# A change to a kernel

A Trainium2 kernel in Tile for eight cores. Each change is traced through the code before it is run; then its result is given, and at the end why.

## The inputs

From the reference program:

~~~python
kernel_name = 'mk_conv_seq_d2_conv_nhwc256_c2f12c'
~~~

The reference program's inputs, by name, type and shape, before any split over the cores:

~~~text
x: bfloat16 [4, 64, 64, 256]
L0_conv_Wf: bfloat16 [256, 32]
L0_conv_bf: bfloat16 [32]
L0_conv_Wg: bfloat16 [256, 32]
L0_conv_bg: bfloat16 [32]
L0_conv_Wh: bfloat16 [256, 128]
L0_conv_bh: bfloat16 [128]
L0_conv_Wo: bfloat16 [128, 256]
L0_conv_bo: bfloat16 [256]
L1_conv_Wq: bfloat16 [256, 256]
L1_conv_Wk: bfloat16 [256, 256]
L1_conv_Wv1: bfloat16 [256, 256]
L1_conv_Wv2: bfloat16 [256, 256]
L1_conv_Wo: bfloat16 [256, 256]
L1_conv_ln_agg_g: bfloat16 [256]
L1_conv_ln_agg_b: bfloat16 [256]
L1_conv_W1: bfloat16 [256, 512]
L1_conv_b1: bfloat16 [512]
L1_conv_W2: bfloat16 [512, 256]
L1_conv_b2: bfloat16 [256]
L1_conv_ln_out_g: bfloat16 [256]
L1_conv_ln_out_b: bfloat16 [256]
~~~

## The kernel

This version passes the check below.

~~~python
import numpy as np
from concourse import bass, mybir
from concourse.libnrt import PhysicalAddress, get_dma_mask_from_physical, logical_to_physical_core_id
from concourse.kernels.custom_comms.operand import DstId, remote_transfer
BF = mybir.dt.bfloat16
F32 = mybir.dt.float32
ALU = mybir.AluOpType
ACTF = mybir.ActivationFunctionType
POOL = mybir.EngineType.Pool
SP = mybir.EngineType.SP
PEE = mybir.EngineType.PE
ACTE = mybir.EngineType.Activation
DVEE = mybir.EngineType.DVE
def input_shard_spec():
    return {"x": (("core_a", "core_b"), None, None, None)}
def _xfer(dst_phys, mask, sem, src, dst):
    pa = PhysicalAddress.from_phys(dst_phys)
    return remote_transfer(
        dst_ids=[DstId(rid=pa.rid, pnc=pa.pnc)], dma_engine_mask=mask, remote_sem=sem.sem, src=src, dst=dst
    )
def _exchange(tc, cc, sem, pairs):
    per = 16 // len(pairs)
    for arm in tc.SwitchCoreId([POOL], n=128):
        me = arm.pa.phys
        free = get_dma_mask_from_physical(me, me ^ 1)
        eng = [e for e in range(16) if free >> e & 1]
        ts = []
        for k, (src, dst) in enumerate(pairs):
            mask = sum(1 << e for e in eng[k * per:(k + 1) * per])
            ts.append(_xfer(me ^ 1, mask, sem, src, dst))
        cc.remote_dma_fused(ts)
    return per * len(pairs)
def _gather_out(tc, cc, sem, src, dst_of_rank, store, acquire):
    for arm in tc.SwitchCoreId([POOL, SP], n=512):
        me = arm.pa.phys
        r = arm.logical % 8
        if r == 0:
            cc.wait_inc(sem, 7 * 8, acquire=acquire)
            store()
            continue
        root = logical_to_physical_core_id(arm.logical - r, arm.node_id_4, trn_type="TRN2")
        free = get_dma_mask_from_physical(me, root)
        eng = [e for e in range(16) if free >> e & 1][:8]
        cc.remote_dma_fused([_xfer(root, sum(1 << e for e in eng), sem, src, dst_of_rank(r))])
def kernel(tc, ins, outs):
    nc = tc.nc
    V, S, G, T = nc.vector, nc.scalar, nc.gpsimd, nc.tensor
    out = outs[0]
    pid = nc.sync.partition_id()
    h = pid % 2
    NP = 8
    stage = [nc.dram_tensor(f"stage{t}", [256, 2, 4, 256], BF) for t in range(NP)]
    from contextlib import ExitStack
    st = ExitStack()
    wp = st.enter_context(tc.sbuf_pool(name="w", bufs=1))
    bigp = st.enter_context(tc.sbuf_pool(name="big", bufs=1))
    sc = ExitStack()
    scp = sc.enter_context(tc.sbuf_pool(name="sc", bufs=1))
    l0 = ExitStack()
    lp = l0.enter_context(tc.sbuf_pool(name="l0", bufs=1, side="right"))
    pp = l0.enter_context(tc.sbuf_pool(name="pp", bufs=4, side="right"))
    xlp = l0.enter_context(tc.sbuf_pool(name="xl", bufs=1, side="right"))
    x = ins["x"]
    xsb = [xlp.tile([128, 16, 256], BF, name=f"xsb{rh}") for rh in range(2)]
    offs = [h * 32, 32 - h * 32]
    for rh in range(2):
        for ch in range(2):
            src = x[0, bass.ds(offs[rh], 32), bass.ds(offs[ch], 32), :].rearrange("(t r) c d -> r c t d", r=2)
            for r in range(2):
                p0 = r * 64 + ch * 32
                nc.sync.dma_start(out=xsb[rh][p0:p0 + 32, :, :], in_=src[r])
    def load(name, shape, src, dt=BF, eng=None):
        t = wp.tile(shape, dt, name=name)
        (eng or nc.gpsimd).dma_start(out=t[:], in_=src)
        return t
    def w3(k):
        return ins[k][:, :].rearrange("(a p) d -> p a d", p=128)
    def col(k):
        return ins[k][:].rearrange("(a p) -> p a", p=128)
    def row(k):
        return ins[k][:].rearrange("(o d) -> o d", o=1)
    identd = nc.inline_tensor(np.eye(128, dtype=np.float32), name="identd")
    identf = load("identf", [128, 128], identd[:, :], dt=F32)
    wf1 = load("wf1", [128, 2, 32], w3("L0_conv_Wf"))
    wg1 = load("wg1", [128, 2, 32], w3("L0_conv_Wg"))
    bfr = load("bfr", [1, 32], row("L0_conv_bf"))
    bgr = load("bgr", [1, 32], row("L0_conv_bg"))
    wh = load("wh", [128, 2, 128], w3("L0_conv_Wh"))
    wo0 = load("wo0", [128, 256], ins["L0_conv_Wo"][:, :])
    bh = load("bh", [128, 1], ins["L0_conv_bh"][:].rearrange("(d o) -> d o", o=1))
    bo = load("bo", [128, 2], col("L0_conv_bo"))
    wq = load("wq", [128, 2, 256], w3("L1_conv_Wq"))
    wk = load("wk", [128, 2, 256], w3("L1_conv_Wk"))
    wv1 = load("wv1", [128, 2, 256], w3("L1_conv_Wv1"))
    wv2 = load("wv2", [128, 2, 256], w3("L1_conv_Wv2"))
    wo1 = load("wo1", [128, 2, 256], w3("L1_conv_Wo"))
    w1 = load("w1", [128, 2, 512], w3("L1_conv_W1"))
    w2 = load("w2", [128, 4, 256], w3("L1_conv_W2"))
    b1 = load("b1", [128, 4], col("L1_conv_b1"))
    g1 = load("g1", [128, 2], col("L1_conv_ln_agg_g"))
    bb1 = load("bb1", [128, 2], col("L1_conv_ln_agg_b"))
    bb1r = load("bb1r", [1, 256], row("L1_conv_ln_agg_b"))
    b2r = load("b2r", [1, 256], row("L1_conv_b2"))
    g2b = load("g2b", [128, 256], row("L1_conv_ln_out_g").to_broadcast([128, 256]))
    b2b = load("b2b", [128, 256], row("L1_conv_ln_out_b").to_broadcast([128, 256]))
    ms = ExitStack()
    ms.enter_context(tc.manual_schedule(engines={PEE, ACTE, DVEE, POOL}))
    ident = wp.tile([128, 128], BF, name="ident")
    V.tensor_copy(ident[:], identf[:])
    wf = wp.tile([128, 2, 4, 32], BF, name="wf")
    wg = wp.tile([128, 2, 4, 32], BF, name="wg")
    V.tensor_copy(wf[:], wf1[:].unsqueeze(2).to_broadcast([128, 2, 4, 32]))
    V.tensor_copy(wg[:], wg1[:].unsqueeze(2).to_broadcast([128, 2, 4, 32]))
    bff = wp.tile([128, 1], F32, name="bff")
    bgf = wp.tile([128, 1], F32, name="bgf")
    ones_row = wp.tile([1, 128], BF, name="ones_row")
    V.memset(ones_row[:], 1.0)
    epst = wp.tile([128, 1], F32, name="epst")
    G.memset(epst[:], 1e-5)
    b1f = wp.tile([128, 4], F32, name="b1f")
    bop = wp.tile([128, 2], F32, name="bop")
    brow = wp.tile([1, 256], BF, name="brow")
    dg1 = wp.tile([128, 2, 256], BF, name="dg1")
    idc = wp.tile([128, 2, 256], BF, name="idc")
    w1g = wp.tile([128, 2, 512], BF, name="w1g")
    wo1c = wp.tile([128, 2, 256], BF, name="wo1c")
    w2c = wp.tile([128, 4, 256], BF, name="w2c")
    def setup_idc():
        V.memset(idc[:], -1.0 / 256.0)
        for a in range(2):
            V.tensor_scalar_add(out=idc[:, a, a * 128:(a + 1) * 128], in0=identf[:], scalar1=-1.0 / 256.0)
    def setup_g():
        for a in range(2):
            V.tensor_scalar_mul(out=dg1[:, a, :], in0=idc[:, a, :], scalar1=g1f[:, a:a + 1])
            V.tensor_scalar_mul(out=w1g[:, a, :], in0=w1[:, a, :], scalar1=g1f[:, a:a + 1])
    def setup_brow():
        V.tensor_copy(g1f[:], g1[:])
        bsum = wp.tile([1, 256], F32, name="bsum")
        V.tensor_add(out=bsum[:], in0=b2r[:], in1=bb1r[:])
        bs1 = wp.tile([1, 1], F32, name="bs1")
        V.reduce_sum(out=bs1[:], in_=bsum[:], axis=mybir.AxisListType.X)
        V.tensor_scalar_mul(out=bs1[:], in0=bs1[:], scalar1=1.0 / 256.0)
        V.tensor_scalar_sub(out=brow[:], in0=bsum[:], scalar1=bs1[:])
    def centre(src, dst, n, sm):
        def f1():
            V.reduce_sum(out=sm[:], in_=src[:], axis=mybir.AxisListType.X)
            V.tensor_scalar_mul(out=sm[:], in0=sm[:], scalar1=1.0 / 256.0)
        def f2():
            for k in range(n):
                V.tensor_scalar_sub(out=dst[:, k, :], in0=src[:, k, :], scalar1=sm[:, k:k + 1])
        return [f1, f2]
    g1f = wp.tile([128, 2], F32, name="g1f")
    sm2 = wp.tile([128, 2], F32, name="sm2")
    sm4 = wp.tile([128, 4], F32, name="sm4")
    setup_parts = [setup_idc, setup_brow, setup_g] + centre(wo1, wo1c, 2, sm2) + centre(w2, w2c, 4, sm4)
    Xo = [scp.tile([128, 2, 8, 64], BF, name=f"Xo{q}") for q in range(4)]
    Xt = [scp.tile([128, 2, 8, 64], BF, name=f"Xt{q}") for q in range(4)]
    Xc = bigp.tile([128, 2, 32, 2, 64], BF, name="Xc")
    Xco = bigp.tile([128, 2, 32, 2, 32], BF, name="Xco")
    qT = scp.tile([128, 2, 32, 64], BF, name="qT")
    kT = scp.tile([128, 2, 64, 64], BF, name="kT")
    Bt = bigp.tile([128, 32, 256], BF, name="Bt")
    cc = st.enter_context(
        tc.collective(
            replica_groups=[list(range(8))],
            shared_outs=[t[:] for t in Xt] + [r[:, :, :, :] for r in stage],
            sems=4 + NP,
        )
    )
    xT = lp.tile([128, 2, 4096], BF, name="xT")
    Fr = lp.tile([128, 4096], BF, name="Fr")
    Gr = lp.tile([128, 2048], BF, name="Gr")
    Vt = lp.tile([128, 32, 130], BF, name="Vt")
    V.memset(Vt[:, :, 128:130], 1.0)
    QB = scp.tile([128, 2, 64, 4, 32], BF, name="QB")
    G.memset(QB[:], 0.0)
    def late_bias():
        ptmp = xtile()
        for a in range(2):
            T.matmul(ptmp[:, a:a + 1], lhsT=wo0[:, a * 128:(a + 1) * 128], rhs=bh[:], start=True, stop=True)
        V.tensor_add(out=bop[:], in0=ptmp[:, 0:2], in1=bo[:])
        ptmp2 = xtile()
        for f in range(4):
            for a in range(2):
                T.matmul(ptmp2[:, f:f + 1], lhsT=w1[:, a, f * 128:(f + 1) * 128], rhs=bb1[:, a:a + 1], start=a == 0, stop=a == 1)
        V.tensor_add(out=b1f[:], in0=ptmp2[:, 0:4], in1=b1[:])
    def unit(u):
        c0 = u * 512
        def tr():
            pt = xtile(BF, 1024)
            for a in range(2):
                for k in range(4):
                    t = u * 4 + k
                    T.transpose(pt[:, a * 512 + k * 128:a * 512 + (k + 1) * 128], xsb[t // 16][:, t % 16, a * 128:(a + 1) * 128], ident[:])
            (S.copy if u == 1 else V.tensor_copy)(xT[:, :, c0:c0 + 512], pt[:].rearrange("p (a c) -> p a c", a=2))
        def fg(w, dst):
            def f():
                pf = xtile()
                for a in range(2):
                    T.matmul(pf[:], lhsT=w[:, a].rearrange("p r d -> p (r d)"), rhs=xT[:, a, c0:c0 + 512], start=a == 0, stop=a == 1)
                if dst is Fr:
                    V.tensor_scalar_add(out=dst[:, c0:c0 + 512], in0=pf[:], scalar1=bff[:])
                else:
                    V.tensor_scalar(out=dst[:, c0:c0 + 512], in0=pf[:], scalar1=bgf[:], scalar2=0.25, op0=ALU.add, op1=ALU.mult)
            return f
        def v():
            pv = xtile()
            for k in range(4):
                d = c0 + k * 128
                for a in range(2):
                    T.matmul(pv[:, k * 128:(k + 1) * 128], lhsT=xT[:, a, d:d + 128], rhs=wh[:, a, :], start=a == 0, stop=a == 1)
            (S.copy if u < 2 else V.tensor_copy)(Vt[:, u * 4:u * 4 + 4, 0:128], pv[:].rearrange("p (k v) -> p k v", k=4))
        gs = [fg(wg, Gr)] if u < 4 else []
        return [tr, fg(wf, Fr)] + gs + [v]
    psX = l0.enter_context(tc.psum_pool(name="psX", bufs=2))
    psS = l0.enter_context(tc.psum_pool(name="psS", bufs=2))
    psO = l0.enter_context(tc.psum_pool(name="psO", bufs=1))
    def xtile(dt=F32, n=512):
        return psX.tile([128, n], dt, name="xb")
    def proj_qk(w, dst, q, g):
        def f():
            pq = xtile()
            for a in range(2):
                T.matmul(pq[:], lhsT=w[:, a, g * 128:(g + 1) * 128], rhs=Xo[q][:, a].rearrange("p r c -> p (r c)"), start=a == 0, stop=a == 1)
            V.tensor_copy(dst[:, g, q * 8:q * 8 + 8, :].rearrange("p r c -> p (r c)"), pq[:])
        return f
    def spread_q(q, g):
        def f():
            for hh in range(4):
                sl = slice(32 * hh, 32 * hh + 32)
                cp = G.tensor_copy
                if q == 3:
                    cp = (S.copy, S.copy, V.tensor_copy, G.tensor_copy)[hh]
                cp(QB[sl, g, :, hh, q * 8:q * 8 + 8], qT[sl, g, q * 8:q * 8 + 8, :].rearrange("p i l -> p l i"))
        return f
    def proj_b(q, m):
        def f():
            pb = xtile()
            for j in range(2):
                for a in range(2):
                    r = m * 4 + j * 2
                    T.matmul(pb[:, j * 256:(j + 1) * 256], lhsT=Xo[q][:, a, r:r + 2, :].rearrange("p r c -> p (r c)"), rhs=wv1[:, a, :], start=a == 0, stop=a == 1)
            r0 = q * 8 + m * 4
            for k in range(2):
                for rep in range(2):
                    (S.copy if q == 3 else V.tensor_copy)(Bt[64 * rep:64 * rep + 64, r0 + k:r0 + k + 3:2, :], pb[64 * k:64 * k + 64, :].rearrange("p (j d) -> p j d", j=2))
        return f
    def proj_k_other(q, g):
        def f():
            pk = xtile()
            r0 = 32 + q * 8
            for a in range(2):
                T.matmul(pk[:], lhsT=wk[:, a, g * 128:(g + 1) * 128], rhs=Xc[:, a, :, :, r0:r0 + 8].rearrange("p j s r -> p r s j"), start=a == 0, stop=a == 1)
            V.tensor_copy(kT[:, g, r0:r0 + 8, :].rearrange("p r c -> p (r c)"), pk[:])
        return f
    def relayout_other(qt):
        for s in range(2):
            for a in range(2):
                V.tensor_copy(Xc[:, a, :, s, 32 + qt * 8:32 + qt * 8 + 8].rearrange("p j r -> p r j"), Xt[qt][:, a, :, (1 - s) * 32:(1 - s) * 32 + 32])
    def relayout_own(dst, q, a, eng):
        eng(dst[:, a, :, :, q * 8:q * 8 + 8].rearrange("p j s r -> p r s j"), Xo[q][:, a].rearrange("p r (s j) -> p r s j", s=2))
    groups = []
    for qt in range(4):
        k = 0
        while k < 32:
            nk = 2
            groups.append((qt, list(range(k, k + nk))))
            k += nk
    stiles = {}
    def emit_S(n):
        qt, gk = groups[n]
        s = psS.tile([128, 2, 512], F32, name="s")
        for i, kt in enumerate(gk):
            T.matmul(s[:, i, :], lhsT=Fr[:, kt * 128:(kt + 1) * 128], rhs=Gr[:, qt * 512:(qt + 1) * 512], start=True, stop=True)
        stiles[n] = s
    ons, onTs = {}, {}
    def normalise_q(qt, o):
        rD = lp.tile([128, 2, 2, 1], F32, name="rD", bufs=2)
        o4 = o[:, :, 0:258].rearrange("p b (c v) -> p b c v", c=2)
        V.reciprocal(rD[:], o4[:, :, :, 128:129])
        on = lp.tile([128, 2, 2, 128], BF, name="on", bufs=2)
        V.tensor_mul(out=on[:], in0=o4[:, :, :, 0:128], in1=rD[:].to_broadcast([128, 2, 2, 128]))
        ons[qt] = on
    def finish_q(qt):
        q0 = qt * 512
        def f1():
            pt = xtile(BF, 512)
            for c in range(4):
                T.transpose(pt[:, c * 128:(c + 1) * 128], ons[qt][:, c // 2, c % 2, :], ident[:])
            onT = lp.tile([128, 512], BF, name="onT", bufs=2)
            V.tensor_copy(onT[:], pt[:])
            onTs[qt] = onT
        def f2(a):
            def f():
                y = xtile()
                T.matmul(y[:], lhsT=wo0[:, a * 128:(a + 1) * 128], rhs=onTs[qt][:], start=True, stop=True)
                V.scalar_tensor_tensor(out=Xo[qt][:, a].rearrange("p r c -> p (r c)"), in0=y[:], scalar=bop[:, a:a + 1], in1=xT[:, a, q0:q0 + 512], op0=ALU.add, op1=ALU.add)
            return f
        def f3():
            n = _exchange(tc, cc, cc.sems[qt], [(Xo[qt][:], Xt[qt][:])])
            cc.wait_inc(cc.sems[qt], n, acquire=[Xt[qt][:]])
            for a in range(2):
                if qt == 3:
                    relayout_own(Xc, qt, a, S.copy)
                else:
                    relayout_own(Xc, qt, a, G.tensor_copy)
                    relayout_own(Xco, qt, a, G.tensor_copy)
        chain = [[f1], [f2(0)], [f2(1), f3]]
        chain += [[proj_qk(wq, qT, qt, g)] for g in range(2)]
        chain += [[proj_qk(wk, kT, qt, g)] for g in range(2)]
        for g in range(2):
            chain[3 + g].append(spread_q(qt, g))
        bs = [proj_b(qt, m) for m in range(2)]
        return chain, bs
    def other_q(qt):
        return [[lambda: relayout_other(qt)]] + [[proj_k_other(qt, g)] for g in range(2)]
    sched = {}
    def at(n, fs):
        sched.setdefault(n, []).extend(fs)
    for u in range(2, 8):
        us = unit(u)
        n0 = (u - 2) * 2
        at(n0, us[:1])
        at(n0 + 1, us[1:])
    at(13, [late_bias])
    for k, f in enumerate(setup_parts):
        at((28, 29, 30, 44, 45, 46, 47)[k], [f])
    for qt in range(3):
        chain, bs = finish_q(qt)
        n0 = 16 * (qt + 1)
        for k, c in enumerate(chain):
            at(n0 + 1 + k, c)
        for k, b in enumerate(bs):
            at(n0 + 9 + k, [b])
        if qt > 0:
            oth = other_q(qt - 1)
            at(n0 + 6, oth[0])
            for k, c in enumerate(oth[1:]):
                at(n0 + 11 + k, c)
    def early_bias():
        pb = xtile()
        for k, r in enumerate((bfr, bgr)):
            rr = wp.tile([1, 4, 32], BF, name=f"brr{k}")
            V.tensor_copy(rr[:], r[:].unsqueeze(1).to_broadcast([1, 4, 32]))
            T.matmul(pb[:, k:k + 1], lhsT=rr[:].rearrange("p a b -> p (a b)"), rhs=ones_row[:, 0:1], start=True, stop=True)
        V.tensor_copy(bff[:], pb[:, 0:1])
        V.tensor_copy(bgf[:], pb[:, 1:2])
    for u in range(2):
        for k, f in enumerate(unit(u)):
            f()
            if u == 0 and k == 0:
                early_bias()
    emit_S(0)
    emit_S(1)
    for n, (qt, gk) in enumerate(groups):
        p = pp.tile([128, 2, 512], BF, name="p")
        S.activation(p[:], stiles.pop(n)[:], ACTF.Exp)
        if n + 2 < len(groups):
            emit_S(n + 2)
        if gk[0] == 0:
            o = psO.tile([128, 2, 512], F32, name="o")
        for i, kt in enumerate(gk):
            for c in range(4):
                T.matmul(o[:, c // 2, (c % 2) * 129:(c % 2) * 129 + 129], lhsT=p[:, i, c * 128:(c + 1) * 128], rhs=Vt[:, kt, 0:129], start=kt == 0 and c % 2 == 0, stop=kt == 31 and c % 2 == 1)
        if gk[-1] == 31:
            normalise_q(qt, o)
        for f in sched.get(n, []):
            f()
    chain, last_b = finish_q(3)
    oth = other_q(2)
    oth[0][0]()
    order = [chain[0], oth[1], chain[1], oth[2], chain[2], chain[3], chain[4], chain[5], chain[6]]
    for c in order:
        for f in c:
            f()
    l0.close()
    mp = st.enter_context(tc.sbuf_pool(name="l1", bufs=1, side="right"))
    yp = st.enter_context(tc.sbuf_pool(name="y", bufs=4, side="right"))
    ps2 = st.enter_context(tc.psum_pool(name="ps2", bufs=2))
    ps1 = st.enter_context(tc.psum_pool(name="ps1", bufs=2))
    psH = st.enter_context(tc.psum_pool(name="psH", bufs=1))
    Ct = mp.tile([128, 32, 256], BF, name="Ct")
    E = mp.tile([128, 2, 2, 64, 32], BF, name="E")
    EBs = [mp.tile([128, 2, 2, 2, 128], BF, name=f"EB{k}") for k in range(3)]
    for eb in EBs:
        G.memset(eb[:], 0.0)
    def one(dt=F32, n=512):
        return ps1.tile([128, n], dt, name="one")
    def proj_b_last(m):
        pb = one()
        for j in range(2):
            for a in range(2):
                r = m * 4 + j * 2
                T.matmul(pb[:, j * 256:(j + 1) * 256], lhsT=Xo[3][:, a, r:r + 2, :].rearrange("p r c -> p (r c)"), rhs=wv1[:, a, :], start=a == 0, stop=a == 1)
        for k in range(2):
            for rep in range(2):
                S.copy(Bt[64 * rep:64 * rep + 64, 24 + m * 4 + k:24 + m * 4 + k + 3:2, :], pb[64 * k:64 * k + 64, :].rearrange("p (j d) -> p j d", j=2))
    def proj_k_last(g):
        pk = one()
        for a in range(2):
            T.matmul(pk[:], lhsT=wk[:, a, g * 128:(g + 1) * 128], rhs=Xc[:, a, :, :, 56:64].rearrange("p j s r -> p r s j"), start=a == 0, stop=a == 1)
        S.copy(kT[:, g, 56:64, :].rearrange("p r c -> p (r c)"), pk[:])
    def proj_c(m, eng):
        pc = one()
        for k in range(2):
            j2 = m * 2 + k
            for a in range(2):
                T.matmul(pc[:, k * 256:(k + 1) * 256], lhsT=Xc[:, a, j2].rearrange("p s l -> p (s l)"), rhs=wv2[:, a, :], start=a == 0, stop=a == 1)
        dst = Ct[:, m * 2:m * 2 + 2, :].rearrange("p i d -> p (i d)")
        if eng == 0:
            V.tensor_copy(dst, pc[:])
        else:
            S.copy(dst, pc[:])
    def scores(g, lb):
        s = ps2.tile([128, 16, 2, 32], F32, name="two")
        for li in range(16):
            l = lb * 16 + li
            T.matmul(s[:, li].rearrange("p s j -> p (s j)"), lhsT=QB[:, g, l].rearrange("p h i -> p (h i)"), rhs=kT[:, g, l, :], start=True, stop=True)
        S.activation(E[:, g, :, lb * 16:lb * 16 + 16, :].rearrange("p s l j -> p l s j"), s[:], ACTF.Exp, scale=float(1.0 / np.sqrt(32.0)))
    ytiles = {}
    pool_pieces = {t: 1 for t in (2, 3, 4, 5, 6, 7, 8, 9, 10, 11, 12, 13)}
    def emit_Y(t, pool=False):
        pcs = [(j2l, ih) for j2l in range(2) for ih in range(2)]
        k = 4 - pool_pieces.get(t, 0)
        for (j2l, ih) in pcs[k:] if pool else pcs[:k]:
            Y = (ypp if pool else yp if t % 3 == 0 else y2p).tile([128, 16, 256], BF, name="Yp" if pool else "Y")
            j2 = t * 2 + j2l
            (G if pool else V).tensor_mul(out=Y[:], in0=Bt[:, ih * 16:ih * 16 + 16, :], in1=Ct[:, j2:j2 + 1, :].to_broadcast([128, 16, 256]))
            ytiles[(t, j2l, ih)] = Y
    Zp = psH.tile([128, 2, 64], F32, name="hbank")
    def zsum(g, lb):
        for li in range(16):
            l = lb * 16 + li
            T.matmul(Zp[:, g], lhsT=ident[:], rhs=E[:, g, :, l, :], start=l == 0, stop=l == 63)
    proj_b_last(0)
    proj_b_last(1)
    relayout_other(3)
    for a in range(2):
        relayout_own(Xco, 3, a, G.tensor_copy)
    scores(0, 0)
    proj_c(0, 0)
    proj_c(1, 0)
    emit_Y(0)
    for g in range(2):
        proj_k_last(g)
    scores(0, 1)
    scores(1, 0)
    scores(1, 1)
    zsum(0, 0)
    zsum(0, 1)
    scores(0, 2)
    scores(0, 3)
    scores(1, 2)
    scores(1, 3)
    for m in range(2, 8):
        proj_c(m, 1)
    for g in range(2):
        for lb in range(2 * (1 - g), 4):
            zsum(g, lb)
    rZ = mp.tile([128, 128], F32, name="rZ")
    V.reciprocal(rZ[:], Zp[:].rearrange("p g j -> p (g j)"))
    rZb = mp.tile([128, 2, 2, 32], BF, name="rZb")
    V.tensor_copy(rZb[:].rearrange("p g s j -> p (g s j)"), rZ[:])
    for m in range(8, 16):
        proj_c(m, 1)
    for g in range(2):
        for s in range(2):
            V.tensor_mul(out=E[:, g, s], in0=E[:, g, s], in1=rZb[:, g, s:s + 1, :].to_broadcast([128, 64, 32]))
    sc.close()
    sp_ = st.enter_context(tc.sbuf_pool(name="sm", bufs=2))
    y2p = st.enter_context(tc.sbuf_pool(name="y2", bufs=5))
    ypp = st.enter_context(tc.sbuf_pool(name="yp", bufs=2))
    eps = 1e-5
    INV = 1.0 / 16.0
    def square(src, ss):
        junk = sp_.tile([128, 256], BF, name="junk")
        S.activation(junk[:], src, ACTF.Square, scale=INV, accum_out=ss)
    def rstd(ss):
        sd = sp_.tile([128, 2], F32, name="sd", bufs=4)
        S.activation(sd[:], ss[:], ACTF.Sqrt, bias=epst[:])
        rs = sp_.tile([128, 2], F32, name="rs", bufs=4)
        V.reciprocal(rs[:], sd[:])
        return rs
    def emit_T(t):
        pt = ps1.tile([128, 2, 2, 128], BF, name="one")
        for j2l in range(2):
            for g in range(2):
                T.transpose(pt[:, j2l, g, :], E[:, g, :, :, t * 2 + j2l].rearrange("p s l -> p (s l)"), ident[:])
        eb = EBs[t % 3]
        for s in range(2):
            ps_ = slice(64 * s, 64 * s + 64)
            S.copy(eb[ps_, :, :, s, :], pt[ps_])
    OTs, hns, hnTs, hss, mss = {}, {}, {}, {}, {}
    hbank = psH.tile([128, 2, 256], F32, name="hbank")
    mbank = psH.tile([128, 2, 256], F32, name="mbank")
    def emit_contr(t):
        PO = ps2.tile([128, 2, 4, 2, 2, 32], F32, name="two")
        eb = EBs[t % 3]
        for j2l in range(2):
            for ih in range(2):
                Y = ytiles.pop((t, j2l, ih))
                for ii in range(16):
                    i = ih * 16 + ii
                    for g in range(2):
                        T.matmul(PO[:, j2l, :, g, :, i].rearrange("p h s -> p s h"), lhsT=Y[:, ii, g * 128:(g + 1) * 128], rhs=eb[:, j2l, g].rearrange("p s (h i) -> p s h i", h=4)[:, :, :, i], start=True, stop=True)
        OT = sp_.tile([128, 2, 2, 64], BF, name="OT")
        for hh in range(4):
            sl = slice(32 * hh, 32 * hh + 32)
            S.copy(OT[sl].rearrange("p g j t -> p j g t"), PO[sl, :, hh].rearrange("p j g s i -> p j g (s i)"))
        OTs[t] = OT
    def emit_Wo(t):
        OT = OTs.pop(t)
        H = hbank[:, t % 2, :]
        for g in range(2):
            T.matmul(H, lhsT=OT[:, g].rearrange("p j t -> p (j t)"), rhs=wo1c[:, g, :], start=g == 0, stop=False)
        for a in range(2):
            T.matmul(H, lhsT=Xco[:, a, t * 2:t * 2 + 2].rearrange("p j s i -> p (j s i)"), rhs=idc[:, a, :], start=False, stop=a == 1)
        if t % 2 == 0:
            hss[t // 2] = sp_.tile([128, 2], F32, name="hss", bufs=4)
        square(H, hss[t // 2][:, t % 2:t % 2 + 1])
    def emit_hn(P):
        rs = rstd(hss.pop(P))
        for k in range(2):
            hn = sp_.tile([128, 256], BF, name="hn", bufs=4)
            S.mul(hn[:], hbank[:, k, :], rs[:, k:k + 1])
            hns[P * 2 + k] = hn
    def emit_hT(t):
        hn = hns.pop(t)
        if t % 2 == 0:
            hnTs[t // 2] = sp_.tile([128, 2, 2, 128], BF, name="hnT", bufs=3)
        hnT = hnTs[t // 2]
        ptr = ps1.tile([128, 2, 128], BF, name="one")
        for a in range(2):
            T.transpose(ptr[:, a, :], hn[:, a * 128:(a + 1) * 128], ident[:])
        S.copy(hnT[:, :, t % 2, :], ptr[:])
    Rs, zs = {}, {}
    def emit_M1(P):
        hnT = hnTs[P]
        R = sp_.tile([128, 4, 256], BF, name="R")
        for fp in range(2):
            m1 = one()
            for k in range(2):
                f = fp * 2 + k
                for a in range(2):
                    T.matmul(m1[:, k * 256:(k + 1) * 256], lhsT=w1g[:, a, f * 128:(f + 1) * 128], rhs=hnT[:, a].rearrange("p a b -> p (a b)"), start=a == 0, stop=a == 1)
            for k in range(2):
                f = fp * 2 + k
                S.activation(R[:, f, :], m1[:, k * 256:(k + 1) * 256], ACTF.Relu, bias=b1f[:, f:f + 1])
        Rs[P] = R
    def emit_M2(t):
        P, k = t // 2, t % 2
        R, hnT = Rs[P], hnTs[P]
        M = mbank[:, t % 2, :]
        for f in range(4):
            T.matmul(M, lhsT=R[:, f, k * 128:(k + 1) * 128], rhs=w2c[:, f, :], start=f == 0, stop=False)
        T.matmul(M, lhsT=ones_row[:], rhs=brow[:], start=False, stop=False)
        for a in range(2):
            T.matmul(M, lhsT=hnT[:, a, k, :], rhs=dg1[:, a, :], start=False, stop=a == 1)
        if k == 0:
            mss[P] = sp_.tile([128, 2], F32, name="mss", bufs=4)
        square(M, mss[P][:, k:k + 1])
    def emit_z(P):
        rs = rstd(mss.pop(P))
        z3 = sp_.tile([128, 2, 256], BF, name="z3", bufs=3)
        z = sp_.tile([128, 2, 256], BF, name="z")
        z2 = z
        for k in range(2):
            S.mul(z[:, k, :], mbank[:, k, :], rs[:, k:k + 1])
        e = V
        e.tensor_mul(out=z2[:], in0=z[:], in1=g2b[:].unsqueeze(1).to_broadcast([128, 2, 256]))
        e.tensor_add(out=z3[:], in0=z2[:], in1=b2b[:].unsqueeze(1).to_broadcast([128, 2, 256]))
        zs[P] = z3
        emit_out(P)
    def emit_out(P):
        z3 = zs.pop(P)
        def store():
            for j2l in range(2):
                for s in range(2):
                    p0 = j2l * 64 + s * 32
                    c0 = P * 4 + j2l + s * 32
                    nc.sync.dma_start(out=out[0, 0:32, c0:c0 + 3:2, :], in_=z3[p0:p0 + 32])
            ov = out[:, :, :, :].rearrange("b (p r) (s j) d -> p b r s j d", p=2, s=2)
            sv = stage[P][:, :, :, :].rearrange("(b p r) s j d -> p b r s (j d)", b=4, p=2)
            nc.sync.dma_start(out=ov[0, 1:4, :, :, P * 4:P * 4 + 4, :].rearrange("b r s j d -> b r s (j d)"), in_=sv[0, 1:4])
            for s in range(2):
                nc.sync.dma_start(out=ov[1, :, :, 1 - s, P * 4:P * 4 + 4, :].rearrange("b r j d -> b r (j d)"), in_=sv[1, :, :, s, :])
        def dst_of_rank(r):
            b, hp = r // 2, r % 2
            v = stage[P][b * 64 + hp * 32:b * 64 + hp * 32 + 32, :, :, :]
            return v.rearrange("i s (t j) d -> j s i t d", t=2)
        _gather_out(tc, cc, cc.sems[4 + P], z3[:], dst_of_rank, store, [stage[P][:, :, :, :]])
    emit_T(0)
    N = 16
    for t in range(N + 5):
        even = t % 2 == 0
        if t + 2 < N:
            emit_Y(t + 2, pool=True)
        if not even and 0 <= t - 3 < N:
            emit_hn((t - 3) // 2)
        if even and 0 <= t - 6 < N:
            emit_z((t - 6) // 2)
        if t + 1 < N:
            emit_Y(t + 1)
            emit_T(t + 1)
        if t < N:
            emit_contr(t)
        if 0 <= t - 1 < N:
            emit_Wo(t - 1)
        if not even and 0 <= t - 3 < N:
            emit_hT(t - 3)
            emit_hT(t - 2)
        if even and 0 <= t - 4 < N:
            emit_M1((t - 4) // 2)
        if not even and 0 <= t - 5 < N:
            emit_M2(t - 5)
            emit_M2(t - 4)
    ms.close()
    st.close()
~~~

## The check

Each version is built for the chip and then run in the instruction-level simulator with its race detector on. The run must end, and the outputs must be finite and agree with the reference within bounds. A version can fail by a data race, a semaphore race, a deadlock, NaN or inf, wrong values, a read of memory that it has not written, or a refusal by the build. The simulator fills memory that was never written with NaN and refuses most reads of bytes that still belong to an earlier tile. Tile gives a tile its slot at its first write; tiles of one tag take their slots in the order in which the code first writes them, while other ready work may be reordered; a deadlock over slots is found when the kernel is built.

## Change 1, to the kernel above

~~~diff
--- before.py
+++ after.py
@@ -46,8 +46,7 @@
     nc = tc.nc
     V, S, G, T = nc.vector, nc.scalar, nc.gpsimd, nc.tensor
     out = outs[0]
-    pid = nc.sync.partition_id()
-    h = pid % 2
+    hs = [nc.sync.partition_id() % 2, nc.scalar.partition_id() % 2]
     NP = 8
     stage = [nc.dram_tensor(f"stage{t}", [256, 2, 4, 256], BF) for t in range(NP)]
     from contextlib import ExitStack
@@ -62,13 +61,16 @@
     xlp = l0.enter_context(tc.sbuf_pool(name="xl", bufs=1, side="right"))
     x = ins["x"]
     xsb = [xlp.tile([128, 16, 256], BF, name=f"xsb{rh}") for rh in range(2)]
-    offs = [h * 32, 32 - h * 32]
-    for rh in range(2):
+    def load_x(rh, t0, t1):
         for ch in range(2):
-            src = x[0, bass.ds(offs[rh], 32), bass.ds(offs[ch], 32), :].rearrange("(t r) c d -> r c t d", r=2)
+            eng, h = ((nc.sync, hs[0]), (nc.scalar, hs[1]))[ch]
+            o = (h * 32, 32 - h * 32)
+            src = x[0, bass.ds(o[rh], 32), bass.ds(o[ch], 32), :].rearrange("(t r) c d -> r c t d", r=2)
             for r in range(2):
                 p0 = r * 64 + ch * 32
-                nc.sync.dma_start(out=xsb[rh][p0:p0 + 32, :, :], in_=src[r])
+                eng.dma_start(out=xsb[rh][p0:p0 + 32, t0:t1, :], in_=src[r][:, t0:t1, :])
+    load_x(0, 0, 16)
+    load_x(1, 0, 16)
     def load(name, shape, src, dt=BF, eng=None):
         t = wp.tile(shape, dt, name=name)
         (eng or nc.gpsimd).dma_start(out=t[:], in_=src)
@@ -113,6 +115,7 @@
     V.tensor_copy(wg[:], wg1[:].unsqueeze(2).to_broadcast([128, 2, 4, 32]))
     bff = wp.tile([128, 1], F32, name="bff")
     bgf = wp.tile([128, 1], F32, name="bgf")
+    bgq = wp.tile([128, 1], F32, name="bgq")
     ones_row = wp.tile([1, 128], BF, name="ones_row")
     V.memset(ones_row[:], 1.0)
     epst = wp.tile([128, 1], F32, name="epst")
@@ -192,13 +195,20 @@
                 for k in range(4):
                     t = u * 4 + k
                     T.transpose(pt[:, a * 512 + k * 128:a * 512 + (k + 1) * 128], xsb[t // 16][:, t % 16, a * 128:(a + 1) * 128], ident[:])
-            (S.copy if u == 1 else V.tensor_copy)(xT[:, :, c0:c0 + 512], pt[:].rearrange("p (a c) -> p a c", a=2))
+            pv = pt[:].rearrange("p (a c) -> p a c", a=2)
+            if u < 2:
+                V.tensor_copy(xT[:, 0, c0:c0 + 512], pv[:, 0])
+                S.copy(xT[:, 1, c0:c0 + 512], pv[:, 1])
+            else:
+                V.tensor_copy(xT[:, :, c0:c0 + 512], pv)
         def fg(w, dst):
             def f():
                 pf = xtile()
                 for a in range(2):
                     T.matmul(pf[:], lhsT=w[:, a].rearrange("p r d -> p (r d)"), rhs=xT[:, a, c0:c0 + 512], start=a == 0, stop=a == 1)
-                if dst is Fr:
+                if u < 2 and dst is Gr:
+                    S.activation(dst[:, c0:c0 + 512], pf[:], ACTF.Identity, bias=bgq[:], scale=0.25)
+                elif dst is Fr:
                     V.tensor_scalar_add(out=dst[:, c0:c0 + 512], in0=pf[:], scalar1=bff[:])
                 else:
                     V.tensor_scalar(out=dst[:, c0:c0 + 512], in0=pf[:], scalar1=bgf[:], scalar2=0.25, op0=ALU.add, op1=ALU.mult)
@@ -345,13 +355,17 @@
             T.matmul(pb[:, k:k + 1], lhsT=rr[:].rearrange("p a b -> p (a b)"), rhs=ones_row[:, 0:1], start=True, stop=True)
         V.tensor_copy(bff[:], pb[:, 0:1])
         V.tensor_copy(bgf[:], pb[:, 1:2])
-    for u in range(2):
-        for k, f in enumerate(unit(u)):
-            f()
-            if u == 0 and k == 0:
-                early_bias()
+        V.tensor_scalar_mul(out=bgq[:], in0=bgf[:], scalar1=0.25)
+    u0, u1 = unit(0), unit(1)
+    u0[0]()
+    early_bias()
+    u0[1]()
+    u0[2]()
     emit_S(0)
     emit_S(1)
+    for f in (u1[0], u0[3], u1[1], u1[2]):
+        f()
+    sched[0].insert(0, u1[3])
     for n, (qt, gk) in enumerate(groups):
         p = pp.tile([128, 2, 512], BF, name="p")
         S.activation(p[:], stiles.pop(n)[:], ACTF.Exp)
@@ -591,28 +605,28 @@
         _gather_out(tc, cc, cc.sems[4 + P], z3[:], dst_of_rank, store, [stage[P][:, :, :, :]])
     emit_T(0)
     N = 16
-    for t in range(N + 5):
+    for t in range(N + 4):
         even = t % 2 == 0
         if t + 2 < N:
             emit_Y(t + 2, pool=True)
+        if not even and 0 <= t - 5 < N:
+            emit_z((t - 5) // 2)
         if not even and 0 <= t - 3 < N:
             emit_hn((t - 3) // 2)
-        if even and 0 <= t - 6 < N:
-            emit_z((t - 6) // 2)
         if t + 1 < N:
             emit_Y(t + 1)
             emit_T(t + 1)
-        if t < N:
-            emit_contr(t)
         if 0 <= t - 1 < N:
             emit_Wo(t - 1)
         if not even and 0 <= t - 3 < N:
             emit_hT(t - 3)
             emit_hT(t - 2)
         if even and 0 <= t - 4 < N:
-            emit_M1((t - 4) // 2)
-        if not even and 0 <= t - 5 < N:
-            emit_M2(t - 5)
             emit_M2(t - 4)
+            emit_M2(t - 3)
+        if t < N:
+            emit_contr(t)
+        if not even and 0 <= t - 3 < N:
+            emit_M1((t - 3) // 2)
     ms.close()
     st.close()
~~~

### Trace

1. Hunks in order.
 - `pid`/`h` become `hs`, one parity value for `nc.sync` and one for `nc.scalar`.
 - The x load becomes `load_x`, with ch=0 on SP and ch=1 on ACT; it touches `xsb0`, `xsb1`.
 - New `bgq` [128,1] F32 in pool `w`.
 - `tr` for u<2 splits its evacuation: DVE takes half 0 and ACT half 1 of one PSUM tile, tag `xb`.
 - `fg` for u<2 into `Gr` uses an ACT Identity with bias `bgq` and scale 0.25.
 - The prologue is reordered: `emit_S(0)`, `emit_S(1)` come before unit 1, and `u1[3]` moves into `sched[0]`.
 - The last loop has N+4 trips, with z on odd t, M2 on even t before contr, and M1 on odd t after contr. It touches `hbank`, `mbank`, tags `one`, `two`, `R`, `hnT`, `z3`, `Yp`, `Y` and gather semaphores 4..11.

2. Load. Does each DMA use a register of its own engine? `eng, h = ((nc.sync, hs[0]), (nc.scalar, hs[1]))[ch]` pairs them, and both `o[rh]` and `o[ch]` come from that `h`. For rh=1, ch=1 and h=1, both offsets are 0. `src` is [2,32,16,256]; `src[r][:, 0:16, :]` is [32,16,256] into `xsb[rh][p0:p0+32, 0:16, :]`. The p0 values 0, 64, 32, 96 cover all 128 partitions, as before. The DMAs are plain bf16 copies, legal from ACT. No later line uses `pid`, the old `h` or `offs`.

3. `bgq`. Who writes it before the Identity reads it? `V.tensor_scalar_mul(out=bgq[:], in0=bgf[:], scalar1=0.25)` ends `early_bias`, after bgf's copy; `u0[2]`, the first reader, runs after `early_bias()`. The value is 0.25·pf + 0.25·bgf, equal to the old (pf+bgf)·0.25. The Trainium skill's ScalarE page gives func(scale·in + bias) with a per-partition bias, so operand and function are legal. Growth is one four-byte column per partition, padded to 32 bytes; no sum is needed.

4. Split evacuation. `pt` is 1024 bf16, 2 KiB, one bank, now read by both DVE and ACT. Can these collide? The Trainium skill's PSUM page counts even two reads by different engines on one bank and quadrant as a collision. Both reads go through the same tile `pt`, however, and Tile's bank tracking serializes any same-bank pair of two engines within a tensor, so a wait separates them. `pv[:, 0]` and `pv[:, 1]` are [128,512], matching `xT[:, a, c0:c0+512]`. The two SBUF writes are disjoint. The local `pv` in `tr` does not reach the tile named `pv` in `v`.

5. Prologue, by hand. `unit(0)` returns [tr, Fr, Gr, v]. Tr0, bias, Fr[0:512] and Gr[0:512] run first. `emit_S(0)` reads Fr[0:256] and Gr[0:512]; `emit_S(1)` reads Fr[256:512]. All of that is from unit 0. Next come tr1, v0 (Vt 0..3), Fr[512:1024] and Gr[512:1024].
 In trip n=0, `emit_S(2)` reads Fr[512:768], written. PV of kt 0,1 reads Vt 0,1, written. At the trip's end `sched[0]`, already created by unit 2's `at(0, us[:1])`, runs `u1[3]` first and fills Vt 4..7. Does anything need Vt 4 sooner? n=1 reads kt 2,3 and n=2 reads kt 4,5, so no. Column 128 is covered by the early memset. The two `s` slots hold S(0) and S(1); S(2) follows Exp(0). Each `xb` tile's evacuation precedes the reuse two tiles later.

6. Last loop, pairs. For P: Wo(2P) at t=2P+1, Wo(2P+1) at 2P+2, hn(P), hT and M1(P) at 2P+3, M2(2P) and M2(2P+1) at 2P+4, z(P) at 2P+5.
 - First: t=1 Wo0, t=2 Wo1, t=3 hn0/hT0,1/M1(0), t=4 M2(0),M2(1), t=5 z0.
 - Middle, P=3: t=7, 8, 9, 10, 11.
 - Last, P=7: Wo14 at 15, Wo15 at 16, hn7/M1(7) at 17, M2(14),M2(15) at 18, z7 at 19, which is the final trip of range(20).
 The conditions admit exactly these: t-5=14 at t=19, t-4=14 at t=18, t-3=14 at t=17. No pair is dropped.

7. Is a bank overwritten too soon? In `hbank`, hn(P) at the top of t=2P+3 precedes Wo(2P+2) in the same trip. In `mbank`, z(P) at 2P+5 precedes M2(2P+2) at 2P+6. A start on one half clears bits of the whole bank, but each group finishes on the in-order PE before the next begins, and the data of the other half stays. Cross-engine reads by `square` against the next half's matmuls are same-tensor, same-bank pairs, which Tile serializes.

8. Slots and cycles. `Yp(t+2)` on Pool needs contr(t), written later. PE now does Wo(t-1), hT and M2 before contr(t): does any of these need Pool work behind `Yp(t+2)`? OT(t-1), `Xco`, hn, R and weights come from ACT, DVE or earlier Pool work; none does. The gather behind it on Pool only sends z3.
 `Y(2)` needs 3 slots of tag y2 while Y(1) holds 4 of 5, so DVE waits on contr(1). Before contr(1), PE has Wo(0), which needs OT(0) and the already read `Zp` slot. At later odd t, hT needs rstd's reciprocal, issued in `emit_hn` before `emit_Y(t+1)`; z's DVE work also precedes it. ACT before contr needs no DVE work after that point. No cycle.

9. Remaining tags. OT(t-1) is read before contr(t) writes the next. R(P) lives from 2P+3 to 2P+4, with two slots. hnT has three and is consumed a trip later. `EBs[(t+1)%3]` was last read by contr(t-2). z3(P) waits for z3(P-3)'s transfer, issued six trips earlier. Gather semaphores stay one per P, with 7·8 increments awaited; rank 0's wait needs only other cores' sends.

10. Weighing. No fault was found in values, order, slots or first reads. The riskiest new access is the shared read of one PSUM bank by DVE and ACT in `tr`; it closes because both reads are of tile `pt`, and Tile orders same-bank engine pairs. The forecast is a pass, with a small remainder for the ACT-side dynamic load and slot scheduling.

Verdict before the run: it passes the check (chance of passing: 88 in 100).

### Result

The version passed the check.

## Why change 1 passed

A near version deadlocked:

~~~text
concourse.bass_interp.DeadlockException: Deadlock detected!
Tile Yp_4734 (needed by I-4735, InstTensorTensor from kernel.py::442) is waiting for a slot of tag 'Yp' (without tag= or offset=, a tile's tag is its name) of pool 'yp' (bufs=2); all of that tag's slots are held by Yp_3401, Yp_4560.
Tile Y_5711 (needed by I-5712, InstTensorTensor from kernel.py::442) is waiting for a slot of tag 'Y' (without tag= or offset=, a tile's tag is its name) of pool 'y2' (bufs=5); all of that tag's slots are held by Y_4562, Y_4564, Y_4566, Y_5707, Y_5709.
If the tiles on a line above must be live at the same time, raise bufs= for their tag or give some of them another tag.
[cut]
~~~

From that version to this one:

~~~diff
--- before.py
+++ after.py
@@ -612,9 +612,9 @@
         if not even and 0 <= t - 5 < N:
             emit_z((t - 5) // 2)
+        if not even and 0 <= t - 3 < N:
+            emit_hn((t - 3) // 2)
         if t + 1 < N:
             emit_Y(t + 1)
             emit_T(t + 1)
-        if not even and 0 <= t - 3 < N:
-            emit_hn((t - 3) // 2)
         if 0 <= t - 1 < N:
             emit_Wo(t - 1)
~~~

The last loop could most easily have broken at the place of `emit_hn` relative to `emit_Y(t + 1)` on the in-order vector queue. `emit_hn` calls `rstd`, whose `V.reciprocal(rs[:], sd[:])` feeds `S.mul(hn[:], ...)`, then `emit_hT`'s transposes on the tensor queue. This change puts `emit_hT` before `emit_contr(t)`, and only contr(t) reads, and so releases, the Y tiles of step t.

On an odd t whose steps t and t + 1 both draw on pool `y2`, `emit_Y(t + 1)` needs more slots than are free until contr(t) runs. Among the trips that run hn, t=7 is the first: step 7 holds three of the five slots and step 8 needs three. With `emit_hn` written after `emit_Y(t + 1)`, as in the near version, the reciprocal queues behind a multiply waiting for a slot. The slot waits for contr(t), contr(t) stands behind `emit_hT`, and that needs the reciprocal. The message names a waiting `Y` with all five slots of `y2` held, and a `Yp` tile on Pool waiting with both slots held; the cycle through the reciprocal is read from the code, since its part of the message is cut.

Here `emit_hn((t - 3) // 2)` precedes `emit_Y(t + 1)`, so the reciprocal is issued before the vector queue can block. In the kernel before the change, `emit_contr(t)` preceded `emit_hT`, and hn already preceded Y.

The trace in hindsight. The forecast was right, and step 8 decided it: hT needs the reciprocal "issued in `emit_hn` before `emit_Y(t+1)`", the order the near version reverses. Step 10 ranks accesses only, with the shared read in `tr` as "the riskiest new access"; it does not weigh the order of `emit_hn` and `emit_Y(t + 1)`, which the near version shows can deadlock the build. Step 8 mislabels `y2` as a tag: it is a pool, and the tag is `Y`. The counts recheck: pair P runs hn at 2P+3, M2 at 2P+4, z at 2P+5, ending at t=19 for P=7; `Y(2)` needs three `y2` slots while `Y(1)` holds four of five. The pass settles the doubts about the ACT-side load and slot scheduling for the build and the simulator only; the chip was not run.

To carry over. When a software-pipelined loop under `tc.manual_schedule` is reordered so that matmul work moves ahead of the step that frees tile slots, check for each engine whose order it fixes that nothing this work depends on is written behind an instruction waiting for those slots.
